# A change to a kernel

A Trainium2 kernel in raw Bass. Each change is traced through the code before it is run; then its result is given, and at the end why.

## The inputs

From the reference program:

~~~python
kernel_name = 'mk_seq_postln_d1_jaxref_r8_d602ba'
_drawn_inputs = setup_inputs
def setup_inputs(seed: int=0):
    np.random.seed(seed)
    _w = jnp.asarray
    def _L0_attn_setup():
        import jax, jax.numpy as jnp
        import numpy as np
        DIM = 128
        N_HEADS = 16
        B, T = (2, 256)
        key = jax.random.key(seed)
        ks = jax.random.split(key, 9)
        s = 1.0 / np.sqrt(DIM)
        return {'x': jax.random.normal(ks[0], (B, T, DIM), dtype=jnp.float32), 'Wq': jax.random.normal(ks[1], (DIM, DIM), dtype=jnp.float32) * s, 'bq': jnp.zeros((DIM,), dtype=jnp.float32), 'Wk': jax.random.normal(ks[2], (DIM, DIM), dtype=jnp.float32) * s, 'bk': jnp.zeros((DIM,), dtype=jnp.float32), 'Wv': jax.random.normal(ks[3], (DIM, DIM), dtype=jnp.float32) * s, 'bv': jnp.zeros((DIM,), dtype=jnp.float32), 'Wo': jax.random.normal(ks[4], (DIM, DIM), dtype=jnp.float32) * s, 'bo': jnp.zeros((DIM,), dtype=jnp.float32)}
    _L0_attn_in = _L0_attn_setup()
    def _L0_ffn_setup():
        import jax, jax.numpy as jnp
        import numpy as np
        B, S, D, E, F = (2, 128, 128, 14, 256)
        key = jax.random.key(seed)
        k0, k1, k2, k3 = jax.random.split(key, 4)
        h = jax.random.normal(k0, (B, S, D), jnp.float32)
        gate_w = jax.random.normal(k1, (E, D), jnp.float32) * 0.02
        w1 = jax.random.normal(k2, (E, D, F), jnp.float32) * (1.0 / np.sqrt(D).astype(np.float32))
        b1 = jnp.zeros((E, F), jnp.float32)
        w2 = jax.random.normal(k3, (E, F, D), jnp.float32) * (1.0 / np.sqrt(F).astype(np.float32))
        b2 = jnp.zeros((E, D), jnp.float32)
        return {'h': h, 'gate_w': gate_w, 'w1': w1, 'b1': b1, 'w2': w2, 'b2': b2}
    _L0_ffn_in = _L0_ffn_setup()
    _d = {'L0_attn_x': _L0_attn_in['x'], 'L0_attn_Wq': _L0_attn_in['Wq'], 'L0_attn_bq': _L0_attn_in['bq'], 'L0_attn_Wk': _L0_attn_in['Wk'], 'L0_attn_bk': _L0_attn_in['bk'], 'L0_attn_Wv': _L0_attn_in['Wv'], 'L0_attn_bv': _L0_attn_in['bv'], 'L0_attn_Wo': _L0_attn_in['Wo'], 'L0_attn_bo': _L0_attn_in['bo'], 'L0_ffn_gate_w': _L0_ffn_in['gate_w'], 'L0_ffn_w1': _L0_ffn_in['w1'], 'L0_ffn_b1': _L0_ffn_in['b1'], 'L0_ffn_w2': _L0_ffn_in['w2'], 'L0_ffn_b2': _L0_ffn_in['b2']}
    _x0 = _d['L0_attn_x']
    _d['L0_attn_x'] = jax.random.normal(jax.random.fold_in(jax.random.key(seed), 1), (8, 512, 128), dtype=_x0.dtype)
    del _x0
    return _d
def setup_inputs(seed=0):
    import zlib
    import numpy as np
    out = dict(_drawn_inputs(seed))
    spreads = {'L0_attn_bq': (0.0, 0.63),
     'L0_attn_bk': (0.0, 0.8),
     'L0_attn_bv': (0.0, 0.1),
     'L0_attn_bo': (0.0, 0.1),
     'L0_ffn_b1': (0.0, 0.348),
     'L0_ffn_b2': (0.0, 0.1)}
    factors = {}
    for name, (base, spread) in spreads.items():
        noise = np.random.default_rng([zlib.crc32(name.encode()), seed]).standard_normal(out[name].shape)
        drawn = base * np.exp(spread * noise) if base else spread * noise
        out[name] = jnp.asarray(drawn.astype(out[name].dtype))
    for name, factor in factors.items():
        out[name] = (out[name] * factor).astype(out[name].dtype)
    return out
~~~

## The kernel

This version passes the check below. Parts that the changes do not touch are left out, as marked.

~~~python
from contextlib import ExitStack
import concourse.bass as bass
from concourse import mybir
ALU = mybir.AluOpType
ACT = mybir.ActivationFunctionType
AX = mybir.AxisListType
F32 = mybir.dt.float32
F32R = mybir.dt.float32r
BF16 = mybir.dt.bfloat16
I32 = mybir.dt.int32
def post_ln_attention_moe(nc, x, xT, WqT, bq, WkT, bk, WvT, bv, WoT, bo, gateT, w1, b1T, w2, b2, out):
    B, T, D = x.shape
    P = 128
    H = 16
    HD = D // H
    NQ = T // P
    NG = H // 4
    E, _, F = w1.shape
    FC = F // P
    NTOK = B * T
    TILES = NTOK // P
    TOPK = 2
    REG = NTOK + P
    ROW = D + 4
    DUMP = E * REG
# ... lines 26 to 28 left out
    WR = 4
# ... lines 30 to 32 left out
    NT = NTOK * TOPK // P + E - 1
    SCALE = 1.0 / float(D) ** 0.5
# ... lines 35 to 41 stand in the diff
            return ctx.enter_context(nc.sbuf_tensor(name, shape, dt))
        def sem(name):
            return ctx.enter_context(nc.semaphore(name))
        dq = nc.dram_tensor("dq", [H, 4, HD, T], F32).ap()
        dk = nc.dram_tensor("dk", [H, 4, HD, T], F32).ap()
# ... lines 47 to 54 stand in the diff
        gate_sb = sb("gate_sb", [P, E])
        bq_sb, bk_sb, bv_sb = (sb(n, [P, 1]) for n in ("bq_sb", "bk_sb", "bv_sb"))
        bo_bc = sb("bo_bc", [P, D])
        experts = sb("experts", [P, E, WCOLS])
        b1_sb = sb("b1_sb", [P, E, FC])
        xT_sb = sb("xT_sb", [P, T])
# ... lines 61 to 67 stand in the diff
        probs = sb("probs", [P, 2, 2, 5 * T])
        oT_sb = sb("oT_sb", [P, T])
        rz = sb("rz", [P, NQ * 4])
        o_sb = sb("o_sb", [P, T])
# ... lines 72 to 75 left out
        st = sb("st", [P, NQ, 6])
        mv = sb("mv", [P, NQ, 2])
# ... lines 78 to 80 left out
        x1 = [sb("x1_first", [P, NQ, ROW]), sb("x1_second", [P, NQ, ROW])]
# ... lines 82 to 84 left out
        lg = sb("lg", [P, NQ, E])
# ... lines 86 to 95 left out
        pos = sb("pos", [P, TOPK, NQ], I32)
        slot = sb("slot", [P, TOPK, NQ])
# ... lines 98 to 118 left out
        psum = ctx.enter_context(nc.psum_tensor("psum", [P, 8, T], F32))
        ps_s = psum[:, 0:4, :].rearrange("p (s k) t -> p s k t", s=2)
        ps_t = psum[:, 4:6, :]
        ps_o = psum[:, 6, :]
        ps_m = psum[:, 7, :]
        S = {n: sem(n) for n in """
            pool_turn dve_turn sp_turn const_loaded weights_loaded experts_loaded bias_placed tab_T
            idents_ready masks_ready iota_ready const_ready kst_zeroed scratch_src scratch_set
            xT_loaded xTv_loaded x_loaded xbo_ready
            q_hi_done k_hi_done qk_stored
# ... lines 129 to 135 stand in the diff
            """.split()}
        ITEMS = ("m", "ot", "q", "k", "v", "on", "wo", "x1t", "lg", "rk")
        filled = {n: sem(n + "_filled") for n in ITEMS}
        drained = {n: sem(n + "_drained") for n in ITEMS}
        xs_loaded = [sem(f"xs_loaded_{r}") for r in range(STEP)]
        y_scattered = [sem(f"y_scattered_{r}") for r in range(STEP)]
        o_loaded = [sem(f"o_loaded_{u}") for u in range(FIN)]
# ... lines 143 to 157 stand in the diff
            return b + (c + n) // NG, (c + n) % NG
# ... lines 159 to 167 stand in the diff
        ORDER = sorted(MISC)
        def before(b, c, k):
            n = ORDER.index((c, k))
            bb = b
            for _ in range(2 * len(ORDER)):
                n -= 1
                if n < 0:
                    n, bb = len(ORDER) - 1, bb - 1
                item = MISC[ORDER[n]]
                ob, _, count = owner(bb, ORDER[n][0], item)
                if live(ob):
                    return item, count + 1
            return None
# ... lines 181 to 187 stand in the diff
            body(B)
        def pipeline(eng, step, count, unroll, lag, lookup=None):
            def body(i, steps):
                found = [None] * (steps + LOOK)
                for r in range(steps):
                    if lookup and r % LOOK == 0:
                        engine, row, top = lookup
                        _, found[r:r + LOOK] = nc.values_load_multi_w_load_instructions(
                            tile_ei[row:row + 1, bass.ds(i * STEP + r, LOOK)], engines=(engine,),
                            min_val=0, max_val=top,
                            skip_runtime_bounds_check_because="the table's entries are clamped as they are made")
                    step(i, r, found[r])
# ... lines 200 to 205 left out
        def expert_steps(eng, step, lag, lookup=None):
# ... lines 207 to 230 left out
        def _(sp):
            def hold(s, n):
                sp.wait_ge(s, n)
                if not isinstance(n, int):
                    sp.sem_inc(S["sp_turn"], 1)
# ... lines 236 to 256 left out
            def load_stacks(b, c):
                if not (isinstance(b, int) and b == 0):
                    hold(S["st_filled"], (b - 1) * NBANK * NG + (c + 1) * NBANK)
                hold(S["qk_stored"], (b + 1) * 96)
# ... lines 261 to 268 stand in the diff
                    if live(nb):
                        if isinstance(nb, int) and nb == 0:
                            if ncg == 0:
                                sp.wait_ge(S["scratch_set"], 16 * 3)
                            sp.wait_ge(S["kst_zeroed"], ncg + 1)
                        load_stacks(nb, ncg)
                    if isinstance(b, int) and (b, c) == (-1, 2):
# ... lines 276 to 303 stand in the diff
                                         ).then_inc(S["xT_loaded"], 16)
                    if c == 1 and live(b) and live(b + 1):
                        hold(filled["v"], b + 1)
                        sp.dma_start(xTv_sb[:], xT[bass.ds(b + 1, 1)].rearrange("b d t -> (b d) t")
# ... lines 308 to 348 left out
            for u in range(FIN):
                sp.wait_ge(out_stored[u], 16 * (B // FIN))
        @block.gpsimd
# ... lines 352 to 366 stand in the diff
                pool.memset(kst[:, c].bitcast(F32), 0.0).then_inc(S["kst_zeroed"], 1)
            pool.iota(rev[:], [[0, NQ], [-1, E]], base=E, channel_multiplier=0,
# ... lines 369 to 381 left out
            def turn():
                pool.sem_inc(S["pool_turn"], 1)
# ... lines 384 to 390 left out
            def body(b):
                for c in range(NG):
                    if live(b):
                        n = (b * NG + c) * NBANK
                        for p in range(2):
                            if c == 1 and p == 1 and live(b - 1):
                                reciprocal_spread(b - 1)
                            pr = probs[:, c % 2, p, :]
                            for upto, view in (
                                    (4, pr[:, 0:4 * T].rearrange("p (n t) -> p n t", t=T)[:, :, 0:P]),
                                    (4, pr[:, 2 * T:4 * T].rearrange("p (n t) -> p n t", t=T)[:, :, 3 * P:4 * P]),
                                    (5, pr[:, 4 * T:5 * T].rearrange("p (n t) -> p n t", t=2 * P)[:, :, 0:P])):
                                pool.wait_ge(S["exp_done"], n + 5 * p + upto)
                                turn()
# ... lines 405 to 410 stand in the diff
                        pool.wait_ge(S["x_loaded"], 16 * (b + 1))
                        turn()
                        if not (isinstance(b, int) and b == 0):
                            pool.wait_ge(drained["wo"], b)
                            turn()
                        else:
# ... lines 417 to 435 stand in the diff
                pool.wait_ge(S["y_copied"], j + 1)
                pool.indirect_dma_start(
                    o_dram, bass.IndirectOffsetOnAxis(xs[:, u, D:D + 1].bitcast(I32), 0), y_sb[:, u, :], None,
                    bounds_check=TOPK * NTOK - 1, oob_is_err=False).then_inc(y_scattered[u], 16)
# ... lines 440 to 460 left out
        def _(act):
# ... lines 462 to 469 left out
            def split_hi(b, name, bias):
# ... lines 471 to 473 left out
                else:
                    act.wait_ge(S["qk_stored"], b * 96)
                act.activation(nat[name + "_hi"][:], ps_m, ACT.Identity, bias=bias[:, 0:1]
                               ).then_inc(S[name + "_hi_done"], 1)
            def body(b):
                for c in range(NG):
# ... lines 480 to 487 stand in the diff
                                act.wait_ge(S["pv_filled"], n + 1)
# ... lines 489 to 494 stand in the diff
                        if item == "m":
                            _, oc, n = owner(b, c, "m")
                            act.wait_ge(filled["m"], n + 1)
                            if not (isinstance(n, int) and n < 2):
                                act.wait_ge(S["m_rows"], 16 * (n - 1))
                            act.activation(nmrow[:, oc % 2, :], ps_m[0:16, 0:P], ACT.Copy).then_inc(drained["m"], 1)
                        if item == "q":
                            split_hi(ob, "q", bq_sb)
                        if item == "k":
                            split_hi(ob, "k", bk_sb)
# ... lines 505 to 511 stand in the diff
                            act.wait_ge(filled["on"], ob + 1)
                            if isinstance(ob, int) and ob == 0:
# ... lines 514 to 526 stand in the diff
                if tile_live(j):
                    u = j % STEP
# ... lines 529 to 531 left out
                    act.activation(xsT[:, u % 2, :], psum[:, u % 2, 0:P], ACT.Copy).then_inc(S["xsT_copied"], 1)
# ... lines 533 to 544 left out
            def fin_step(i, r, _):
# ... lines 546 to 548 left out
                for k in range(TOPK):
                    for n in range(NQ):
                        last = act.activation(diag[:, u % 2, k, n, :], ident[:], ACT.Copy,
# ... lines 552 to 556 left out
        def _(pe):
            def score_unit(b, c, u):
                n = (b * NG + c) * NUNIT + u
                if u == 0:
# ... lines 561 to 581 stand in the diff
                    pe.wait_ge(S["m_rows"], 16 * (b * NG + c + 1))
                if not (isinstance(n, int) and n < 2):
                    pe.wait_ge(S["exp_done"], n - 1)
                pair, kk = k // 5, k % 5
                for g in (2 * pair, 2 * pair + 1):
# ... lines 587 to 607 stand in the diff
                    return
                prev = before(b, c, k)
                if prev is not None:
                    pe.wait_ge(drained[prev[0]], prev[1])
# ... lines 612 to 621 stand in the diff
                    pe.wait_ge(S["xT_loaded"], 16 * (ob + 1))
                    last = pe.matmul(ps_m, (wq_sb if item == "q" else wk_sb)[:], xT_sb[:], start=True, stop=True)
                if item == "v":
# ... lines 625 to 627 left out
                    for i in range(NQ):
                        last = pe.matmul(ps_m[:, P * i:P * i + P], xTv_sb[:, P * i:P * i + P], wv_sb[:],
# ... lines 630 to 648 left out
                if item == "rk":
# ... lines 650 to 652 left out
                    for i in range(NQ):
                        for o in range(i + 1, NQ):
                            pe.matmul(ps_m[:, E * o:E * o + E], ones[:], hotb[:, i, :], start=False, stop=False,
                                      skip_group_check=True)
                        last = pe.matmul(ps_m[:, EB:EB + E], ones[:], hotb[:, i, :], start=False, stop=(i == NQ - 1),
                                         skip_group_check=True)
                last.then_inc(filled[item], 1)
            def body(b):
                for c in range(NG):
                    sb_, sc_ = ahead(b, c, 2)
# ... lines 663 to 677 stand in the diff
            pe.wait_ge(drained["rk"], B)
            pe.wait_ge(S["tab_link"], TAB_STEPS)
            pe.transpose(ps_m[0:2, 0:P], tile_tab[:], ident[:]).then_inc(S["tab_T"], 1)
# ... lines 681 to 728 left out
        def _(dve):
            def linker(s, base):
                n = [0]
                def link(ins):
                    n[0] += 1
                    ins.then_inc(s, 1)
                    dve.wait_ge(s, base + n[0])
                return link
            dve.memset(probs[0:H, 0, 0, 0:T], 0.0).then_inc(S["scratch_src"], 1)
# ... lines 738 to 756 stand in the diff
                    return
                first = isinstance(ob, int) and ob == 0
                done = drained[item]
                if item in ("q", "k"):
                    dve.wait_ge(S[item + "_hi_done"], ob + 1)
                    bias = bq_sb if item == "q" else bk_sb
                    if not first:
                        dve.wait_ge(S["qk_stored"], ob * 96)
# ... lines 765 to 798 stand in the diff
                    dve.wait_ge(S["rank_link"], 5 * ob + 1)
                    dve.tensor_tensor(nxt[:], nxt[:], ps_m[:, EB:EB + E], ALU.add).then_inc(done, 1)
# ... lines 801 to 807 stand in the diff
                    k, cur, n = (0, lg, 0) if part == 0 else (1, lg2, 6)
                    if part == 0:
                        dve.wait_ge(drained["lg"], b + 1)
# ... lines 811 to 827 left out
                if part == 5:
                    top_wait(b, 10)
                    dve.tensor_tensor(hot[1][:], rev[:], bc(top[:, 3, :]), ALU.is_equal).then_inc(link, 1)
                    top_wait(b, 11)
                    dve.tensor_tensor(hotb[:], hot[0][:], hot[1][:], ALU.add).then_inc(S["hot_ready"], 1)
                if part == 6:
                    dve.tensor_tensor(lgm[:, bass.ds(b * EB, EB)].rearrange("p (i e) -> p i e", i=NQ), lg[:],
# ... lines 835 to 847 stand in the diff
                    for k, t in ((0, tmp), (1, tm1)):
                        dve.tensor_tensor(t[:], hot[k][:], rank[:], ALU.mult).then_inc(link, 1)
                if part == 1:
                    for k, t in ((0, tmp), (1, tm1)):
                        dve.wait_ge(link, 5 * b + 2 + k)
                        dve.tensor_reduce(posf[:, k, :], t[:], AX.X, ALU.add).then_inc(link, 1)
                if part == 2:
                    dve.wait_ge(link, 5 * (b + 1))
# ... lines 856 to 867 stand in the diff
                for c in range(NG):
                    if isinstance(b, int) and b == -1 and c == 1:
                        dve.memset(ones[:], 1.0).then_inc(S["const_ready"], 1)
                        dve.memset(vst[:, :, :, HD + 1:32], 0.0).then_inc(S["const_ready"], 1)
# ... lines 872 to 893 stand in the diff
                        if (c, k) in RANK_AT and live(b - 1):
                            for part in RANK_AT[c, k]:
                                rank_part(b - 1, part)
# ... lines 897 to 964 left out
                        dve.sem_inc(S["dve_turn"], 1)
                    for n in range(NQ):
                        dve.wait_ge(S["fin_stats"], NQ * q + n + 1)
                        dve.sem_inc(S["dve_turn"], 1)
# ... lines 969 to 1005 left out
~~~

## The check

Each version is built for the chip and then run in the instruction-level simulator with its race detector on. The run must end, and the outputs must be finite and agree with the reference within bounds. A version can fail by a data race, a semaphore race, a deadlock, NaN or inf, wrong values, a read of memory that it has not written, or a refusal by the build. The simulator fills memory that was never written with NaN and refuses most reads of bytes that still belong to an earlier tile.

## Change 1, to the kernel above

~~~diff
--- before.py
+++ after.py
@@ -35,7 +35,7 @@
     EPS = 1e-5
     NEG = -1e30
     NBANK = 10
-    NUNIT = 6
+    NUNIT = 5
     EB = NQ * E
     with ExitStack() as ctx:
         def sb(name, shape, dt=F32):
@@ -47,8 +47,8 @@
         xs_dram = nc.dram_tensor("xs_dram", [DUMP + P, ROW], F32).ap()
         o_dram = nc.dram_tensor("o_dram", [TOPK * NTOK, D], F32).ap()
         ident = sb("ident", [P, P])
-        cmask = sb("cmask", [P, P])
-        identr, cmaskr = sb("identr", [P, P], F32R), sb("cmaskr", [P, 2, P], F32R)
+        hident = sb("hident", [P, 3, P], BF16)
+        hmask = sb("hmask", [P, 3, 2, P], BF16)
         tri = sb("tri", [P, P], BF16)
         ones = sb("ones", [P, P], BF16)
         wq_sb, wk_sb, wv_sb, wo_sb = (sb(n, [P, P]) for n in ("wq_sb", "wk_sb", "wv_sb", "wo_sb"))
@@ -61,7 +61,7 @@
         xTv_sb = sb("xTv_sb", [P, T])
         nat = {n: sb(n, [P, T], F32R) for n in ("q_hi", "q_lo", "k_hi", "k_lo")}
         qst = sb("qst", [P, NG, T], F32R)
-        kst = sb("kst", [P, NG, 4, T], F32R)
+        kst = sb("kst", [P, NG, 2, T], F32R)
         vst = sb("vst", [P, NQ, H, 32])
         nmax = sb("nmax", [P, NG, 16])
         nmrow = sb("nmrow", [16, 2, P], F32R)
@@ -129,7 +129,7 @@
             m_rows st_filled exp_done s_filled s_reduced masked
             pv_filled oT_copied rz_ready
             stats_ready aggr_ready vpe_ready rstd_ready x1_ready x1_ids x1b_ready xr_copied
-            top_link hot_ready rank_link pos_ready scattered
+            top_link hot_ready rank_link pos_ready scattered slot_ready
             gate_exp tab_link tables_ready padded gate_link
             xsT_filled xsT_copied w_copied h_filled gelu_done y_filled y_copied
             diag_ready summed clipped residual_added fin_stats fin_aggr fin_vpe fin_rstd fin_ready
@@ -143,15 +143,25 @@
         out_stored = [sem(f"out_stored_{u}") for u in range(FIN)]
         qk_loaded = [sem(f"qk_loaded_{c}") for c in range(NG)]
         MISC = {
-            (0, 1): "m", (0, 3): "q", (0, 5): "k", (0, 7): "v", (0, 9): "ot",
-            (1, 1): "m", (1, 2): "on", (1, 4): "wo", (1, 9): "ot",
-            (2, 1): "m", (2, 2): "x1t", (2, 4): "lg", (2, 9): "ot",
-            (3, 1): "m", (3, 3): "rk", (3, 9): "ot"}
-        LN_AT = (1, 6)
-        TOP_AT = {(2, 5): (0, 1, 2, 3), (2, 6): (4, 5), (3, 1): (6,)}
-        RANK_AT = {(3, 4): (0, 1, 2)}
-        UNIT_AT = {0: 0, 2: 1, 3: 2, 5: 3, 7: 4, 8: 5}
-        PV_AT = 5
+            (0, 0): "q", (0, 3): "m", (0, 4): "k", (0, 8): "v",
+            (1, 0): "on", (1, 2): "wo", (1, 4): "m",
+            (2, 1): "m", (2, 2): "x1t", (2, 4): "lg",
+            (3, 1): "m", (3, 3): "rk"}
+        UNIT_AT = {0: 0, 2: 1, 4: 2, 6: 3, 8: 4}
+        UNIT_PARTS = ([(0, 3, 0)], [(1, 3, 0)], [(0, 2, 0), (0, 0, 3 * P)], [(1, 2, 0), (1, 0, 3 * P)],
+                      [(0, 1, 0), (1, 1, 2 * P)])
+        UNIT_K = {u: k for k, u in UNIT_AT.items()}
+        PV_AT = {1: (0,), 3: (1,), 5: (3, 2)}
+        PV_MASKS = {0: 4, 1: 4, 3: 5, 2: 6}
+        OT_COPY_AT, OT_AT = 6, 7
+        SHARED_AT = {(0, 2): "q", (0, 6): "k", (1, 3): "wo", (2, 5): "lg", (3, 5): "rk"}
+        STATS_AT = {(1, 4): (0, 1), (1, 5): (2, 3)}
+        AGGR_AT = (1, 5)
+        LN_AT = {(1, 8): (0, 1), (1, 9): (2, 3)}
+        TOP_AT = {(2, 6): (0,), (2, 7): (1,), (2, 8): (2,), (2, 9): (3,), (3, 0): (4,), (3, 1): (5,), (3, 2): (6,)}
+        RANK_AT = {(3, 5): (0,), (3, 6): (1,), (3, 7): (2,)}
+        NTOP = 13
+        SCATTER_AT = {(3, 1): (0, 1), (0, 0): (2, 3, 4), (0, 1): (5, 6, 7)}
         def live(b):
             return not isinstance(b, int) or 0 <= b < B
         def ahead(b, c, n):
@@ -159,9 +169,6 @@
         def owner(b, c, item):
             if item == "m":
                 bb, cc = ahead(b, c, 1)
-                return bb, cc, bb * NG + cc
-            if item == "ot":
-                bb, cc = ahead(b, c, -1)
                 return bb, cc, bb * NG + cc
             bb = b + {"q": 1, "k": 1, "v": 0}.get(item, -1)
             return bb, None, bb
@@ -181,7 +188,8 @@
         def batches(eng, body):
             body(-1)
             body(0)
-            with eng.Fori(1, B - 2) as b:
+            body(1)
+            with eng.Fori(2, B - 2) as b:
                 body(b)
             body(B - 2)
             body(B - 1)
@@ -261,8 +269,16 @@
                 sp.dma_start(qst[:, c, :].bitcast(F32), dq.rearrange("(g c) r d t -> c g (r d) t", c=NG)[c]
                              ).then_inc(qk_loaded[c], 16)
                 for g in range(4):
-                    sp.dma_start(kst[32 * g:32 * g + 32, c, g, :].bitcast(F32),
+                    sp.dma_start(kst[32 * g:32 * g + 32, c, g % 2, :].bitcast(F32),
                                  dk[NG * g + c].rearrange("r d t -> (r d) t")).then_inc(qk_loaded[c], 16)
+            def store_parts(b, name):
+                d, hi_done = (dq, "q_hi_done") if name == "q" else (dk, "k_hi_done")
+                hi_parts, lo_part = ((0, 1), 2) if name == "q" else ((0, 2), 1)
+                hold(S[hi_done], b + 2)
+                for r in hi_parts:
+                    sp.dma_start(d[:, r], nat[name + "_hi"][:].bitcast(F32)).then_inc(S["qk_stored"], 16)
+                hold(drained[name], b + 2)
+                sp.dma_start(d[:, lo_part], nat[name + "_lo"][:].bitcast(F32)).then_inc(S["qk_stored"], 16)
             def body(b):
                 for c in range(NG):
                     nb, ncg = ahead(b, c, 3)
@@ -276,28 +292,19 @@
                         load_weights()
                     if isinstance(b, int) and (b, c) == (0, 2):
                         load_experts()
-                    for k in range(NBANK):
-                        item = MISC.get((c, k))
-                        if item == "m":
-                            ob, oc, n = owner(b, c, "m")
-                            if live(ob):
-                                hold(drained["m"], n + 1)
-                                sp.dma_start(qst[24:P:32, oc, :].bitcast(F32).rearrange("g (i q) -> g i q", i=NQ),
-                                             nmrow[:, oc % 2, :].bitcast(F32)
-                                             ).then_inc(S["m_rows"], 16)
                     if c == 0 and live(b + 1):
                         if not (isinstance(b, int) and b < 0):
                             for cc in range(NG):
                                 hold(qk_loaded[cc], (b + 1) * 80)
-                        for name, d, hi_done in (("q", dq, "q_hi_done"), ("k", dk, "k_hi_done")):
-                            hold(S[hi_done], b + 2)
-                            hi_parts, lo_part = ((0, 1), 2) if name == "q" else ((0, 2), 1)
-                            for r in hi_parts:
-                                sp.dma_start(d[:, r],
-                                             nat[name + "_hi"][:].bitcast(F32)).then_inc(S["qk_stored"], 16)
-                            hold(drained[name], b + 2)
-                            sp.dma_start(d[:, lo_part],
-                                         nat[name + "_lo"][:].bitcast(F32)).then_inc(S["qk_stored"], 16)
+                        store_parts(b, "q")
+                    ob, oc, n = owner(b, c, "m")
+                    if live(ob):
+                        hold(drained["m"], n + 1)
+                        sp.dma_start(qst[24:P:32, oc, :].bitcast(F32).rearrange("g (i q) -> g i q", i=NQ),
+                                     nmrow[:, oc % 2, :].bitcast(F32)
+                                     ).then_inc(S["m_rows"], 16)
+                    if c == 0 and live(b + 1):
+                        store_parts(b, "k")
                         if live(b + 2):
                             hold(filled["k"], b + 2)
                             sp.dma_start(xT_sb[:], xT[bass.ds(b + 2, 1)].rearrange("b d t -> (b d) t")
@@ -352,15 +359,19 @@
         def _(pool):
             pool.memset(kst[:, 0].bitcast(F32), 0.0).then_inc(S["kst_zeroed"], 1)
             pool.memset(ident[:], 0.0).then_inc(S["idents_ready"], 1)
-            pool.memset(cmask[:], 0.0).then_inc(S["masks_ready"], 1)
+            pool.memset(hmask[:], 0.0).then_inc(S["masks_ready"], 1)
             pool.memset(tri[:], 1.0).then_inc(S["masks_ready"], 1)
+            pool.memset(hident[:], 0.0).then_inc(S["masks_ready"], 1)
             pool.wait_ge(S["idents_ready"], 1)
             pool.affine_select(out=ident[:], in_=ident[:], compare_op=ALU.not_equal, fill=1.0, base=0,
                                pattern=[[-1, P]], channel_multiplier=1).then_inc(S["idents_ready"], 1)
             pool.memset(kst[:, 1].bitcast(F32), 0.0).then_inc(S["kst_zeroed"], 1)
-            pool.wait_ge(S["masks_ready"], 2)
-            pool.affine_select(out=cmask[:], in_=cmask[:], compare_op=ALU.is_ge, fill=NEG, base=0,
-                               pattern=[[-1, P]], channel_multiplier=1).then_inc(S["masks_ready"], 1)
+            pool.wait_ge(S["masks_ready"], 3)
+            pool.affine_select(out=hmask[:], in_=hmask[:], compare_op=ALU.is_ge, fill=NEG, base=-(P // 2),
+                               pattern=[[P // 2, 3], [0, 2], [-1, P]], channel_multiplier=1
+                               ).then_inc(S["masks_ready"], 1)
+            pool.affine_select(out=hident[:], in_=hident[:], compare_op=ALU.not_equal, fill=1.0, base=-(P // 2),
+                               pattern=[[P // 2, 3], [-1, P]], channel_multiplier=1).then_inc(S["masks_ready"], 1)
             pool.affine_select(out=tri[:], in_=tri[:], compare_op=ALU.is_gt, fill=0.0, base=0,
                                pattern=[[1, P]], channel_multiplier=-1).then_inc(S["masks_ready"], 1)
             for c in range(2, NG):
@@ -405,6 +416,7 @@
                                 pool.affine_select(out=view, in_=view, compare_op=ALU.is_ge, fill=0.0, base=0,
                                                    pattern=[[0, view.shape[1]], [1, P]], channel_multiplier=-1
                                                    ).then_inc(S["masked"], 1)
+                            send_rows(b, c, p)
                     if c == 1 and not live(b) and live(b - 1):
                         reciprocal_spread(b - 1)
                     if c == 2 and live(b):
@@ -417,19 +429,45 @@
                             pool.wait_ge(S["weights_loaded"], 16 * 7)
                         pool.tensor_tensor(xbo[:], xb[:], bo_bc[:].unsqueeze(1).to_broadcast([P, NQ, D]),
                                            ALU.add).then_inc(S["xbo_ready"], 1)
-                    if c == 3 and live(b - 1):
-                        pool.wait_ge(S["pos_ready"], b)
-                        turn()
-                        pool.wait_ge(S["x1_ids"], b)
-                        turn()
-                        pool.wait_ge(S["x1b_ready"], b)
-                        turn()
-                        for k in range(TOPK):
-                            for i in range(NQ):
-                                turn()
-                                pool.indirect_dma_start(
-                                    xs_dram, bass.IndirectOffsetOnAxis(pos[:, k, i:i + 1], 0), x1[k][:, i, :], None,
-                                    bounds_check=DUMP - 1).then_inc(S["scattered"], 16)
+                    if c == 2 and live(b - 1):
+                        place_ids(b - 1)
+                    if not live(b):
+                        for p in range(2):
+                            send_rows(b, c, p)
+            def place_ids(b):
+                if not (isinstance(b, int) and b == 0):
+                    pool.wait_ge(S["scattered"], b * NQ * TOPK * 16)
+                    turn()
+                    pool.wait_ge(S["slot_ready"], b)
+                    turn()
+                for k in range(TOPK):
+                    pool.tensor_copy(x1[k][:, :, D:D + 1].bitcast(I32), slot[:, k, :].unsqueeze(2)
+                                     ).then_inc(S["x1_ids"], 1)
+                pool.wait_ge(S["x1_ids"], TOPK * (b + 1))
+                turn()
+                pool.tensor_scalar(slot[:], slot[:], float(T), None, ALU.add).then_inc(S["slot_ready"], 1)
+            def send_rows(b, c, p):
+                if (c, p) not in SCATTER_AT:
+                    return
+                ob = b - 1 if c == 3 else b - 2
+                if not live(ob):
+                    return
+                if c == 3:
+                    pool.wait_ge(S["pos_ready"], ob + 1)
+                    turn()
+                    pool.wait_ge(S["x1_ids"], TOPK * (ob + 1))
+                    turn()
+                    pool.wait_ge(S["x1b_ready"], ob + 1)
+                    turn()
+                these = SCATTER_AT[c, p]
+                if c == 3 and isinstance(b, int) and b == B:
+                    these = range(TOPK * NQ)
+                for n in these:
+                    k, i = n // NQ, n % NQ
+                    turn()
+                    pool.indirect_dma_start(
+                        xs_dram, bass.IndirectOffsetOnAxis(pos[:, k, i:i + 1], 0), x1[k][:, i, :], None,
+                        bounds_check=DUMP - 1).then_inc(S["scattered"], 16)
             batches(pool, body)
             for j in range(NT):
                 u = j % STEP
@@ -480,8 +518,7 @@
                     for k in range(NBANK):
                         if live(b):
                             exp_bank(b, c, k)
-                        item = MISC.get((c, k))
-                        if k == PV_AT:
+                        if k == OT_COPY_AT:
                             ob, oc = ahead(b, c, -1)
                             if live(ob):
                                 n = ob * NG + oc
@@ -489,6 +526,10 @@
                                 if not (isinstance(n, int) and n == 0):
                                     act.wait_ge(filled["ot"], n)
                                 act.activation(oT_sb[:], ps_o, ACT.Copy).then_inc(S["oT_copied"], 1)
+                        if (c, k) == (2, 7) and live(b - 1):
+                            act.wait_ge(S["x1_ready"], NQ * b)
+                            act.activation(x1[1][:, :, 0:D], x1[0][:, :, 0:D], ACT.Copy).then_inc(S["x1b_ready"], 1)
+                        item = MISC.get((c, k - 1))
                         if item is None or not live(owner(b, c, item)[0]):
                             continue
                         ob = owner(b, c, item)[0]
@@ -505,7 +546,7 @@
                         if item == "v":
                             act.wait_ge(filled["v"], ob + 1)
                             if isinstance(ob, int) and ob == 0:
-                                act.wait_ge(S["const_ready"], 6)
+                                act.wait_ge(S["const_ready"], 4)
                             act.activation(vst[:].rearrange("p i h w -> p (i h) w")[:, :, 0:HD],
                                            ps_m.rearrange("p (n d) -> p n d", d=HD), ACT.Copy).then_inc(drained["v"], 1)
                         if item == "on":
@@ -514,13 +555,11 @@
                                 act.wait_ge(S["weights_loaded"], 16 * 7)
                             act.activation(onT_sb[:], ps_m, ACT.Identity, bias=bv_sb[:, 0:1]).then_inc(drained["on"], 1)
                         if item == "x1t":
-                            act.wait_ge(S["x1_ready"], NQ * (ob + 1))
-                            act.activation(x1[1][:, :, 0:D], x1[0][:, :, 0:D], ACT.Copy).then_inc(S["x1b_ready"], 1)
                             act.wait_ge(filled["x1t"], ob + 1)
                             act.activation(x1T_sb[:], ps_m, ACT.Copy).then_inc(drained["x1t"], 1)
             batches(act, body)
             pad_rows(act, mybir.EngineType.Activation, E // 2, E)
-            act.wait_ge(S["top_link"], 15 * B)
+            act.wait_ge(S["top_link"], NTOP * B)
             act.activation(lgm[:], lgm[:], ACT.Exp).then_inc(S["gate_exp"], 1)
             act.activation(dm[:], dm[:], ACT.Exp).then_inc(S["gate_exp"], 1)
             def step(j):
@@ -561,21 +600,27 @@
                     pe.wait_ge(qk_loaded[c], 80 * (b + 1))
                 if not (isinstance(n, int) and n < 2):
                     pe.wait_ge(S["s_reduced"], n - 1)
-                pair, kind = u // 3, u % 3
-                for h in range(2):
-                    g = 2 * pair + h
-                    parts = {0: [(3, h, 0)], 1: [(2, h, 0), (0, h, 3 * P)], 2: [(1, 0, 2 * P * h)]}[kind]
-                    for i, bank, at in parts:
-                        w = P * (i + 1)
-                        last_of_bank = kind < 2 or h == 1
-                        pe.matmul(ps_s[:, u % 2, bank, at:at + w], qst[:, c, P * i:P * i + P], kst[:, c, g, 0:w],
-                                  start=True, stop=False, skip_group_check=True)
-                    if last_of_bank:
-                        blocks = {0: ps_s[:, u % 2, h, 3 * P:T], 1: ps_s[:, u % 2, h, 2 * P:T],
-                                  2: ps_s[:, u % 2, 0, :].rearrange("p (h w) -> p h w", h=2)[:, :, P:2 * P]}[kind]
-                        mask = cmaskr[:, 0, :] if kind == 0 else cmaskr[:]
-                        last = pe.matmul(blocks, identr[:], mask, start=False, stop=True, skip_group_check=True)
-                last.then_inc(S["s_filled"], 1)
+                halves = (1, 0) if UNIT_K[u] // 5 == 0 else (0, 1)
+                for e, i, at in UNIT_PARTS[u]:
+                    for h in halves:
+                        w, rows = P * (i + 1), slice(64 * h, 64 * h + 64)
+                        pe.matmul(ps_s[:, (c + u) % 2, h, at:at + w], qst[rows, c, P * i:P * i + P], kst[rows, c, e, 0:w],
+                                  start=(at == 0), stop=False, skip_group_check=True)
+                for s in range(2):
+                    for h in halves:
+                        rows, plane = slice(64 * h, 64 * h + 64), 1 + s - h
+                        bank = ps_s[:, (c + u) % 2, h, :]
+                        if u < 2:
+                            diag_blocks = bank[:, 3 * P:T].rearrange("p (n w) -> p n w", w=P)[:, :, 64 * s:P]
+                        elif u < 4:
+                            diag_blocks = bank[:, 2 * P:T].rearrange("p (n w) -> p n w", w=P)[:, :, 64 * s:P]
+                        else:
+                            diag_blocks = bank.rearrange("p (n w) -> p n w", w=2 * P)[:, :, P + 64 * s:2 * P]
+                        blocks = diag_blocks.shape[1]
+                        last = pe.matmul(diag_blocks, hident[rows, plane, :], hmask[rows, plane, 0:blocks, 64 * s:P],
+                                         start=False, stop=(s == 1), skip_group_check=True)
+                        if s == 1:
+                            last.then_inc(S["s_filled"], 1)
             def score_bank(b, c, k):
                 n = (b * NG + c) * NBANK + k
                 if k == 0:
@@ -587,21 +632,31 @@
                     for j in range(NQ):
                         at, w = seg(g, j)
                         if at // T == kk:
-                            last = pe.matmul(ps_t[:, k % 2, at % T:at % T + w], kst[:, c, g, P * j:P * j + P],
-                                             qst[:, c, P * j:T], start=True, stop=True)
+                            last = pe.matmul(ps_t[:, k % 2, at % T:at % T + w],
+                                             kst[64 * pair:64 * pair + 64, c, g % 2, P * j:P * j + P],
+                                             qst[64 * pair:64 * pair + 64, c, P * j:T], start=True, stop=True)
                 last.then_inc(S["st_filled"], 1)
-            def pv(b, c):
+            def pv(b, c, tiles):
                 n = b * NG + c
-                pe.wait_ge(S["masked"], 6 * (n + 1))
-                pe.wait_ge(drained["v"], b + 1)
-                if not (isinstance(n, int) and n == 0):
-                    pe.wait_ge(S["oT_copied"], n)
-                for j in range(NQ):
+                pe.wait_ge(S["masked"], 6 * n + max(PV_MASKS[j] for j in tiles))
+                if 0 in tiles:
+                    pe.wait_ge(drained["v"], b + 1)
+                    if not (isinstance(n, int) and n == 0):
+                        pe.wait_ge(drained["ot"], n)
+                for j in tiles:
                     for g in range(4):
                         at, w = seg(g, j)
                         last = pe.matmul(ps_o[32 * g:32 * g + 32, P * j:T], vst[:, j, 4 * g + c, :],
-                                         probs[:, c % 2, g // 2, at:at + w], start=(j == 0), stop=(j == NQ - 1))
-                last.then_inc(S["pv_filled"], 1)
+                                         probs[:, c % 2, g // 2, at:at + w], start=(j == 0), stop=(j == 2),
+                                         skip_group_check=True)
+                if 2 in tiles:
+                    last.then_inc(S["pv_filled"], 1)
+            def turn_back(b, c):
+                n = b * NG + c
+                pe.wait_ge(S["oT_copied"], n + 1)
+                for i in range(NQ):
+                    last = pe.transpose(ps_o[:, P * i:P * i + P], oT_sb[:, P * i:P * i + P], ident[:])
+                last.then_inc(filled["ot"], 1)
             def shared(b, c, k, item):
                 ob, oc, n = owner(b, c, item)
                 if not live(ob):
@@ -612,10 +667,6 @@
                 if item == "m":
                     pe.wait_ge(S["s_reduced"], NUNIT * (n + 1))
                     last = pe.transpose(ps_m[0:16, 0:P], nmax[:, oc, :], ident[:])
-                if item == "ot":
-                    pe.wait_ge(S["oT_copied"], n + 1)
-                    for i in range(NQ):
-                        last = pe.transpose(ps_m[:, P * i:P * i + P], oT_sb[:, P * i:P * i + P], ident[:])
                 if item in ("q", "k"):
                     if isinstance(ob, int) and ob == 0:
                         pe.wait_ge(S["const_loaded"], 64)
@@ -663,15 +714,17 @@
                     pb_, pc_ = ahead(b, c, -1)
                     if isinstance(b, int) and b == -1 and c == 2:
                         pe.wait_ge(S["idents_ready"], 2)
-                        pe.wait_ge(S["masks_ready"], 4)
-                        pe.wait_ge(S["const_ready"], 6)
+                        pe.wait_ge(S["masks_ready"], 6)
+                        pe.wait_ge(S["const_ready"], 4)
                     for k in range(NBANK):
                         if live(b):
                             score_bank(b, c, k)
                         if k in UNIT_AT and live(sb_):
                             score_unit(sb_, sc_, UNIT_AT[k])
-                        if k == PV_AT and live(pb_):
-                            pv(pb_, pc_)
+                        if k in PV_AT and live(pb_):
+                            pv(pb_, pc_, PV_AT[k])
+                        if k == OT_AT and live(pb_):
+                            turn_back(pb_, pc_)
                         if (c, k) in MISC:
                             shared(b, c, k, MISC[(c, k)])
             batches(pe, body)
@@ -738,19 +791,38 @@
             dve.memset(probs[0:H, 1, 0, 0:T], 1.0).then_inc(S["scratch_src"], 1)
             def reduce_unit(b, c, u):
                 n = (b * NG + c) * NUNIT + u
-                dve.wait_ge(S["s_filled"], n + 1)
-                pair, kind = u // 3, u % 3
-                ps = ps_s[:, u % 2]
-                mx = nmax[:, c, :].rearrange("p (g i) -> p g i", g=4)[:, 2 * pair:2 * pair + 2, :]
-                if kind == 0:
-                    todo = [(mx[:, :, 3], ps[:, :, :])]
-                elif kind == 1:
-                    todo = [(mx[:, :, 2], ps[:, :, 0:3 * P]), (mx[:, :, 0], ps[:, :, 3 * P:T])]
+                dve.wait_ge(S["s_filled"], 2 * n + 2)
+                ps = ps_s[:, (c + u) % 2]
+                mx = nmax[:, c, :].rearrange("p (h e i) -> p h e i", h=2, e=2)
+                if u < 2:
+                    todo = [(mx[:, :, u, 3], ps)]
+                elif u < 4:
+                    todo = [(mx[:, :, u - 2, 2], ps[:, :, 0:3 * P]), (mx[:, :, u - 2, 0], ps[:, :, 3 * P:T])]
                 else:
-                    todo = [(mx[:, :, 1], ps[:, 0, :].rearrange("p (h w) -> p h w", h=2))]
+                    todo = [(mx[:, :, :, 1], ps.rearrange("p h (e w) -> p h e w", e=2))]
                 for o, i in todo:
                     last = dve.tensor_reduce(o, i, AX.X, ALU.max, negate=True)
                 last.then_inc(S["s_reduced"], 1)
+            def normalise(b, c):
+                n = b * NG + c
+                dve.wait_ge(filled["ot"], n + 1)
+                if c == 0 and not (isinstance(b, int) and b == 0):
+                    dve.wait_ge(filled["on"], b)
+                turned = ps_o.rearrange("p (n w) -> p n w", w=32)
+                dve.reciprocal(rz[:].unsqueeze(2), turned[:, :, HD:HD + 1]).then_inc(S["rz_ready"], 1)
+                dve.wait_ge(S["rz_ready"], n + 1)
+                o = o_sb[:].rearrange("p (n c d) -> p n c d", c=NG, d=HD)[:, :, c, :]
+                dve.tensor_tensor(o, turned[:, :, 0:HD], rz[:].unsqueeze(2).to_broadcast([P, NQ * 4, HD]),
+                                  ALU.mult).then_inc(drained["ot"], 1)
+            def statistics(b, rows):
+                dve.wait_ge(drained["wo"], b + 1)
+                for i in rows:
+                    dve.bn_stats(st[:, i, :], y[:, i, :]).then_inc(S["stats_ready"], 1)
+            def aggregates(b):
+                for i in range(NQ):
+                    dve.wait_ge(S["stats_ready"], NQ * b + i + 1)
+                    dve.sem_inc(S["dve_turn"], 1)
+                    dve.bn_aggr(mv[:, i, :], st[:, i, :]).then_inc(S["aggr_ready"], 1)
             def shared(b, c, item):
                 ob, oc, n = owner(b, c, item)
                 if not live(ob):
@@ -765,34 +837,17 @@
                     dve.scalar_tensor_tensor(out=nat[item + "_lo"][:], in0=ps_m, scalar=bias[:, 0:1],
                                              in1=nat[item + "_hi"][:].bitcast(F32), op0=ALU.add,
                                              op1=ALU.subtract).then_inc(done, 1)
-                if item == "ot":
-                    dve.wait_ge(filled["ot"], n + 1)
-                    if oc == 0 and not first:
-                        dve.wait_ge(filled["on"], ob)
-                    pv = ps_m.rearrange("p (n w) -> p n w", w=32)
-                    dve.reciprocal(rz[:].unsqueeze(2), pv[:, :, HD:HD + 1]).then_inc(S["rz_ready"], 1)
-                    dve.wait_ge(S["rz_ready"], n + 1)
-                    o = o_sb[:].rearrange("p (n c d) -> p n c d", c=NG, d=HD)[:, :, oc, :]
-                    dve.tensor_tensor(o, pv[:, :, 0:HD], rz[:].unsqueeze(2).to_broadcast([P, NQ * 4, HD]),
-                                      ALU.mult).then_inc(done, 1)
                 if item == "wo":
                     dve.wait_ge(filled["wo"], ob + 1)
                     dve.wait_ge(S["xbo_ready"], ob + 1)
                     dve.tensor_tensor(y[:].rearrange("p i d -> p (i d)"), ps_m,
                                       xbo[:].rearrange("p i d -> p (i d)"), ALU.add).then_inc(done, 1)
-                    dve.wait_ge(done, ob + 1)
-                    for i in range(NQ):
-                        dve.bn_stats(st[:, i, :], y[:, i, :]).then_inc(S["stats_ready"], 1)
-                    for i in range(NQ):
-                        dve.wait_ge(S["stats_ready"], NQ * ob + i + 1)
-                        dve.sem_inc(S["dve_turn"], 1)
-                        dve.bn_aggr(mv[:, i, :], st[:, i, :]).then_inc(S["aggr_ready"], 1)
                 if item == "lg":
                     dve.wait_ge(filled["lg"], ob + 1)
                     dve.tensor_copy(lg[:].rearrange("p i e -> p (i e)"), ps_m[:, 0:EB]).then_inc(done, 1)
                 if item == "rk":
                     dve.wait_ge(filled["rk"], ob + 1)
-                    dve.wait_ge(S["top_link"], 15 * (ob + 1))
+                    dve.wait_ge(S["top_link"], NTOP * (ob + 1))
                     dve.tensor_tensor(rank[:], ps_m[:, 0:EB].rearrange("p (i e) -> p i e", i=NQ),
                                       nxt[:].unsqueeze(1).to_broadcast([P, NQ, E]), ALU.add
                                       ).then_inc(S["rank_link"], 1)
@@ -801,7 +856,7 @@
             def bc(a):
                 return a.unsqueeze(2).to_broadcast([P, NQ, E])
             def top_wait(b, n):
-                dve.wait_ge(S["top_link"], 15 * b + n)
+                dve.wait_ge(S["top_link"], NTOP * b + n)
             def top_part(b, part):
                 link = S["top_link"]
                 if part in (0, 3):
@@ -835,13 +890,6 @@
                                       bc(top[:, 0, :]), ALU.subtract).then_inc(link, 1)
                     dve.tensor_tensor(dm[:, bass.ds(b * NQ, NQ)], top[:, 2, :], top[:, 0, :], ALU.subtract
                                       ).then_inc(link, 1)
-                    if not (isinstance(b, int) and b == 0):
-                        dve.wait_ge(S["top_link"], 15 * b)
-                    dve.tensor_copy(x1[0][:, :, D:D + 1].bitcast(I32), slot[:, 0, :].unsqueeze(2)).then_inc(link, 1)
-                    dve.tensor_copy(x1[1][:, :, D:D + 1].bitcast(I32), slot[:, 1, :].unsqueeze(2)
-                                    ).then_inc(S["x1_ids"], 1)
-                    dve.wait_ge(S["x1_ids"], b + 1)
-                    dve.tensor_scalar(slot[:], slot[:], float(T), None, ALU.add).then_inc(link, 1)
             def rank_part(b, part):
                 link = S["rank_link"]
                 if part == 0:
@@ -856,12 +904,12 @@
                     if not (isinstance(b, int) and b == 0):
                         dve.wait_ge(S["scattered"], b * NQ * TOPK * 16)
                     dve.tensor_copy(pos[:], posf[:]).then_inc(S["pos_ready"], 1)
-            def layernorm_rows(b):
+            def layernorm_rows(b, rows):
                 if not (isinstance(b, int) and b == 0):
                     dve.wait_ge(S["scattered"], b * NQ * TOPK * 16)
                     dve.wait_ge(S["xr_copied"], 16 * b)
                 dve.wait_ge(S["rstd_ready"], b + 1)
-                for i in range(NQ):
+                for i in rows:
                     dve.tensor_scalar(x1[0][:, i, 0:D], y[:, i, :], mv[:, i, 0:1], rstd[:, i:i + 1],
                                       ALU.subtract, ALU.mult).then_inc(S["x1_ready"], 1)
             def body(b):
@@ -872,22 +920,24 @@
                         dve.memset(vst[:, :, :, HD:HD + 1], 1.0).then_inc(S["const_ready"], 1)
                         dve.memset(x1[0][:, :, D:ROW], 0.0)
                         dve.memset(x1[1][:, :, D:ROW], 0.0)
-                        dve.wait_ge(S["idents_ready"], 2)
-                        dve.tensor_copy(identr[:], ident[:]).then_inc(S["const_ready"], 1)
-                        dve.wait_ge(S["masks_ready"], 4)
-                        dve.tensor_copy(cmaskr[:], cmask[:].unsqueeze(1).to_broadcast([P, 2, P])
-                                        ).then_inc(S["const_ready"], 1)
                     if isinstance(b, int) and b == B - 2 and c == 1:
                         dve.wait_ge(S["weights_loaded"], 16 * 7)
                         dve.tensor_copy(experts[:, :, B1_AT:W2_AT], b1_sb[:]).then_inc(S["bias_placed"], 1)
                     sb_, sc_ = ahead(b, c, 2)
+                    pb_, pc_ = ahead(b, c, -1)
                     for k in range(NBANK):
                         if k in UNIT_AT and live(sb_):
                             reduce_unit(sb_, sc_, UNIT_AT[k])
-                        if (c, k) in MISC:
-                            shared(b, c, MISC[(c, k)])
-                        if (c, k) == LN_AT and live(b - 1):
-                            layernorm_rows(b - 1)
+                        if k == OT_AT and live(pb_):
+                            normalise(pb_, pc_)
+                        if (c, k) in SHARED_AT:
+                            shared(b, c, SHARED_AT[(c, k)])
+                        if (c, k) in STATS_AT and live(b - 1):
+                            statistics(b - 1, STATS_AT[c, k])
+                        if (c, k) == AGGR_AT and live(b - 1):
+                            aggregates(b - 1)
+                        if (c, k) in LN_AT and live(b - 1):
+                            layernorm_rows(b - 1, LN_AT[c, k])
                         if (c, k) in TOP_AT and live(b - 1):
                             for part in TOP_AT[c, k]:
                                 top_part(b - 1, part)
~~~

### Trace

1. Hunks in order.
 - NUNIT goes from 6 to 5. `cmask/identr/cmaskr` become bf16 `hident`, `hmask`. `kst` shrinks to [P,4,2,T].
 - Semaphore `slot_ready` is new. The schedule tables are replaced, "ot" leaves MISC, and body(1) is peeled.
 - SP: kst loads use `g % 2`, and `store_parts` puts the m row between the q and k stores.
 - Pool: mask constants, `place_ids` (slot, x1 id columns, x1_ids) and `send_rows` (split scatter).
 - ACT: items come one k later, the oT copy is at k=6, and the x1b copy is at (2,7).
 - PE: scores over 64-row halves, pv split by tile, `turn_back` into ps_o.
 - DVE: new `reduce_unit`, `normalise`, split statistics and layernorm; top_link 15 to 13; const_ready 6 to 4.

2. Stack packing. Loads go to `kst[32 * g:32 * g + 32, c, g % 2, :]`. g=0 takes rows 0-31 plane 0, g=1 rows 32-63 plane 1, g=2 rows 64-95 plane 0, g=3 rows 96-127 plane 1. A read with `rows = 64h..64h+63` and plane e therefore holds head g=2h+e, and its other 32 rows are the memset zeros. `kst_zeroed` covers `kst[:, c]`, which is both planes. `score_bank` reads rows 64*pair with g%2, the same mapping. qst is loaded on all 128 rows (4 parts x 8 x 4). Five DMAs of 16 still give 80.

3. Mask values. hmask keeps 0 where p+64(plane-1)-col >= 0; hident has 1 at col = p+64(plane-1). With plane=1+s-h and p=64h+r, both resolve to query 64s+r. For s=0, queries 0-63 get columns 0-127; for s=1, queries 64-127 get columns 64-127. The omitted columns 0-63 are always visible to queries 64-127. Planes run 0 to 2, within shape 3. -1e30 times 0 is 0, so no NaN arises.

4. Where the mask lands. u<2 puts i=3 over 0:512, diagonal 384:512. u=2,3 put i=2 at 0:384 and i=0 at 384:512, diagonals 256:384 and 384:512. u=4 puts two i=1 blocks of 256, diagonals 128:256 and 384:512. All match `diag_blocks`. Both matmul operands are bf16.

5. Do the start flags lose partial sums? `start=(at == 0)` is the first write in each bank h; the second part finds clear bits and overwrites disjoint columns, and the mask then adds. The Trainium skill's PSUM page describes this idiom as working. Another hazard it names is different row tiles in one bank: here half h always writes bank h. In ps_t the pair changes at k=5, but reuse of a bank waits on `exp_done >= n-1`.

6. Unit slots. n = (4b+c)*5+u has the parity of c+u, so `(c + u) % 2` alternates globally. `s_reduced >= n-1` means unit n-2 is reduced. PE increments s_filled twice per unit and DVE waits 2n+2. The skill states that matmuls complete in program order, so both banks are done. nmax columns (h e i) equal g*4+i; u=0..4 fill all 16. The m transpose waits 5(n+1).

7. pv. Tile order is 0,1,3,2. j=0 covers all 512 columns of each quadrant with start; j=2 is last and carries stop and pv_filled. Mask counts per step are 3 per p. Count 4 is p=1's first view (heads of banks 0-3), 5 is the 3P:4P view of banks 2-3, and 6 is bank 4. `seg` is left out, but the exp layout implied by these views (j=0 in banks 0-1, j=1 and j=3 in banks 2-3, j=2 in bank 4) agrees with {0:4,1:4,3:5,2:6}.

8. ps_o handoff. pv(n) waits `drained["ot"] >= n`. ACT copies after pv_filled n+1, PE transposes after oT_copied n+1, DVE reads after filled ot n+1, and its multiply increments drained ot. Every engine change on bank 6 has a wait. oT_sb is rewritten only after `filled["ot"] >= n`. o_sb reuse at c=0 waits filled["on"] b; for b=1 that is at (1,7), while "on" was issued at (1,0).

9. Deadlock in one steady batch. ACT at k=6 needs PE k=5 and 6; PE k=7 needs ACT k=6; DVE k=7 needs PE k=7. q: PE (0,0), ACT k=1, DVE (0,2), then m at PE (0,3). k: PE (0,4), ACT k=5, DVE (0,6), then v at (0,8). on (1,0), wo (1,2), DVE (1,3). lg (2,4), DVE (2,5); hot_ready at (3,1), rk at PE (3,3), DVE (3,5). Each wait points to earlier work.

10. ps_m chain through `before`. The first k (body -1) finds m dead and waits drained q 1. m at (-1,3) waits drained k 1. "on" in body B goes back to rk of B-1 and waits B-1. Counts exist.

11. SP. q store, drained m, m row, k store follow PE's (0,0), (0,3), (0,4). qk_stored remains 48+48=96. dq/dk overwrite follows qk_loaded of all four c; (b,3) was queued at the start of step (b,0). No cycle.

12. Scatter. Batch ob sends 0,1 at (ob+1,3,1), 2-4 at (ob+2,0,0), 5-7 at (ob+2,0,1). For body B at c=3 `these = range(TOPK * NQ)` sends all eight. Body 1 must be peeled because ob=-1 at c=0; symbolic b starts at 2 with ob=0. Total is 8 per batch. Pool waits pos_ready at (3,1) only after its p=1 masks; DVE reaches (3,7) needing no later mask. rank part 2 waits the preceding batch's scatter, completed from step 0.

13. Ids moved to Pool. Is the id column overwritten under a scatter? `place_ids` waits scattered b*128. Its copies precede slot's add through `x1_ids >= 2(b+1)`; the next copy waits slot_ready b. Columns D and 0:D do not overlap, so DVE layernorm and the ACT copy are disjoint from it. DVE's early memset of D:ROW precedes s_reduced, which leads through m, m_rows and st_filled to exp_done on Pool. The first writer of slot and the reader behind xr_copied are in omitted lines; the printed lines show no conflict.

14. Counts. Two link increments left top_part, 15-2=13. Two copies left const_ready, 6-2=4. masks_ready: three memsets plus three selects is 6, and the inner wait is 3. x1b waits NQ*b for batch b-1, which is right.

15. Layernorm. Stats rows 0-1 then 2-3, aggregates at (1,5), LN at (1,8) and (1,9). Pool's `reciprocal_spread` at (1, p=1) can wait for these, since DVE (1,5) needs no mask of (b,1). y and rows are each written once.

16. SBUF. Constants grow 256 bytes per partition, kst frees 16 KiB.

17. Nothing printed fails. The riskiest new access is the pv/turn-back sharing of ps_o, closed by `pe.wait_ge(drained["ot"], n)`. Residual doubt lies in the omitted first write of slot. The forecast is a pass.

Verdict before the run: it passes the check (chance of passing: 80 in 100).

### Result

The version passed the check. It also gave the right result on a Trainium2 chip.

## Why change 1 passed

A near version failed with a data race:

~~~text
PsumBankConflict: PSUM bank conflict (core 0): PE WRITE(psum) and the earlier DVE READ(psum) both use PSUM bank 1, partitions 0-31, and nothing orders them: the earlier instruction is DVE instruction #16 and engine PE is only synchronized with DVE instructions through #15.
Prior Instruction I-6274 : DVE TensorReduce wait:S[s_filled]>=10 out=[dt.float32@nmax_set+1:[[64, 128], [4, 4]]] in=[dt.float32@psum_set:[[4096, 128], [256, 4], [1, 256]]] op=AluOpType.max axis=AxisListType.X negate=True  update:S[s_reduced]++1
[cut]
~~~

From that version to this one:

~~~diff
--- before.py
+++ after.py
@@ -189,5 +189,6 @@
             body(-1)
             body(0)
-            with eng.Fori(1, B - 2) as b:
+            body(1)
+            with eng.Fori(2, B - 2) as b:
                 body(b)
             body(B - 2)
@@ -604,10 +605,10 @@
                     for h in halves:
                         w, rows = P * (i + 1), slice(64 * h, 64 * h + 64)
-                        pe.matmul(ps_s[:, u % 2, h, at:at + w], qst[rows, c, P * i:P * i + P], kst[rows, c, e, 0:w],
+                        pe.matmul(ps_s[:, (c + u) % 2, h, at:at + w], qst[rows, c, P * i:P * i + P], kst[rows, c, e, 0:w],
                                   start=(at == 0), stop=False, skip_group_check=True)
                 for s in range(2):
                     for h in halves:
                         rows, plane = slice(64 * h, 64 * h + 64), 1 + s - h
-                        bank = ps_s[:, u % 2, h, :]
+                        bank = ps_s[:, (c + u) % 2, h, :]
                         if u < 2:
                             diag_blocks = bank[:, 3 * P:T].rearrange("p (n w) -> p n w", w=P)[:, :, 64 * s:P]
@@ -792,5 +793,5 @@
                 n = (b * NG + c) * NUNIT + u
                 dve.wait_ge(S["s_filled"], 2 * n + 2)
-                ps = ps_s[:, u % 2]
+                ps = ps_s[:, (c + u) % 2]
                 mx = nmax[:, c, :].rearrange("p (h e i) -> p h e i", h=2, e=2)
                 if u < 2:
~~~

The place that could most easily have broken is the score slot. With `NUNIT = 5` the unit number is `n = (b * NG + c) * NUNIT + u`, and PE guards a slot only with `pe.wait_ge(S["s_reduced"], n - 1)`. That wait says unit n-2 has been reduced, so it protects a slot only if units n and n-2 share it and n-1 uses the other.

Five is odd, so consecutive groups change parity. `ps_s[:, (c + u) % 2, ...]` on PE and `ps_s[:, (c + u) % 2]` on DVE have the parity of n, because `b * NG * 5` is even and 5c has the parity of c.

The near version used `u % 2`. There u=4 (n=4) and the next group's u=0 (n=5) both took slot 0, while n=5 waited only for `s_reduced` 4, meaning units 0 to 3. The message fits exactly: the DVE reduction waits `s_filled` >= 10, which is 2*4+2, reads four blocks of 256 per partition from the psum base (banks 0 and 1), the u=4 form, and PE writes bank 1 without waiting for it. With six units, `u % 2` equalled n's parity, which protected the earlier kernel. The rule comes from the code; the bank conflict rule is in the Trainium skill's PSUM page.

The trace in hindsight. The forecast was right. Step 6 decided it: parity of c+u equals parity of n, and `s_reduced >= n-1` means n-2 is reduced. 5*(4b+c)+u confirms it.

Step 12 gives the right reason for the peel: "Body 1 must be peeled because ob=-1 at c=0". In body 1, `b - 2` is -1, so batch -1 is skipped by `live`; that is true, and the peel is needed since a symbolic b is always live. 

Step 7 rested on left-out `seg`, and step 13 on the left-out first write of `slot` and the omitted `xr_copied` lines; the pass settles these doubts for the simulator, and the chip run gave the right result.

To carry over. When the number of units per group changes from even to odd, check that a two-slot index follows the global unit number that the reuse wait counts, not the index within the group.
